# A change to a kernel

A Trainium2 kernel in Tile. Each change is traced through the code before it is run; then its result is given, and at the end why.

## The reference

~~~python
import numpy as np
import jax
import jax.numpy as jnp
def _softmax(x, axis=-1):
    return jax.nn.softmax(x, axis=axis)
def _gelu(x):
    return jax.nn.gelu(x, approximate=True)
def _silu(x):
    return jax.nn.silu(x)
def _sigmoid(x):
    return jax.nn.sigmoid(x)
def _layernorm(x, axis=-1, eps=1e-05):
    m = jnp.mean(x, axis=axis, keepdims=True)
    v = jnp.var(x, axis=axis, keepdims=True)
    return (x - m) / jnp.sqrt(v + eps)
def _scatter_add(tgt, idx, src, axis=0):
    return tgt.at[idx].add(src)
def _segment_sum(src, seg, n):
    return jax.ops.segment_sum(src, seg, n)
kernel_name = 'mk_adaln_d1_jaxref_r8_7e6d00'
def setup_inputs(seed: int=0):
    np.random.seed(seed)
    _w = jnp.asarray
    def _L0_attn_setup():
        import jax, jax.numpy as jnp
        import numpy as np
        B, S, D = (8, 256, 128)
        EPS = 1e-07
        def _loc_weights(steps):
            idx = jnp.arange(steps)
            location = jnp.abs(idx[None, :] - idx[:, None]).astype(jnp.float32)
            lw = 1.0 / (location + EPS) * (location != 0).astype(jnp.float32)
            return lw
        key = jax.random.key(seed)
        kx, kw = jax.random.split(key)
        x = jax.random.normal(kx, (B, S, D), dtype=jnp.float32)
        limit = float(np.sqrt(6.0 / (D + D)))
        W = jax.random.uniform(kw, (D, D), dtype=jnp.float32, minval=-limit, maxval=limit)
        b = jnp.zeros((D,), dtype=jnp.float32)
        return {'x': x, 'W': W, 'b': b}
    _L0_attn_in = _L0_attn_setup()
    def _L0_ffn_setup():
        import jax, jax.numpy as jnp
        import numpy as np
        D_MODEL, D_FF, N_EXPERTS, TOP_K = (128, 512, 8, 2)
        BATCH, SEQ = (2, 256)
        key = jax.random.key(seed)
        ks = jax.random.split(key, 10)
        s = 0.02
        return {'x': jax.random.normal(ks[0], (BATCH, SEQ, D_MODEL), jnp.float32), 'Wg': jax.random.normal(ks[1], (D_MODEL, N_EXPERTS), jnp.float32) * s, 'W1': jax.random.normal(ks[2], (N_EXPERTS, D_MODEL, D_FF), jnp.float32) * s, 'b1': jnp.zeros((N_EXPERTS, D_FF), jnp.float32), 'W2': jax.random.normal(ks[3], (N_EXPERTS, D_FF, D_MODEL), jnp.float32) * s, 'b2': jnp.zeros((N_EXPERTS, D_MODEL), jnp.float32), 'Ws1': jax.random.normal(ks[4], (D_MODEL, D_FF), jnp.float32) * s, 'bs1': jnp.zeros((D_FF,), jnp.float32), 'Ws2': jax.random.normal(ks[5], (D_FF, D_MODEL), jnp.float32) * s, 'bs2': jnp.zeros((D_MODEL,), jnp.float32)}
    _L0_ffn_in = _L0_ffn_setup()
    _L0_c = _w((lambda *s: np.random.randn(*s).astype(np.float32) * 0.05)(8, 128))
    _L0_wmod = _w((lambda *s: np.random.randn(*s).astype(np.float32) * 0.05)(128, 6 * 128) * 128 ** (-0.5))
    _d = {'L0_attn_x': _L0_attn_in['x'], 'L0_attn_W': _L0_attn_in['W'], 'L0_attn_b': _L0_attn_in['b'], 'L0_ffn_Wg': _L0_ffn_in['Wg'], 'L0_ffn_W1': _L0_ffn_in['W1'], 'L0_ffn_b1': _L0_ffn_in['b1'], 'L0_ffn_W2': _L0_ffn_in['W2'], 'L0_ffn_b2': _L0_ffn_in['b2'], 'L0_ffn_Ws1': _L0_ffn_in['Ws1'], 'L0_ffn_bs1': _L0_ffn_in['bs1'], 'L0_ffn_Ws2': _L0_ffn_in['Ws2'], 'L0_ffn_bs2': _L0_ffn_in['bs2'], 'L0_c': _L0_c, 'L0_wmod': _L0_wmod}
    _x0 = _d['L0_attn_x']
    _d['L0_attn_x'] = jax.random.normal(jax.random.fold_in(jax.random.key(seed), 1), (8, 1024, 128), dtype=_x0.dtype)
    del _x0
    return _d
def reference(L0_attn_x, L0_attn_W, L0_attn_b, L0_ffn_Wg, L0_ffn_W1, L0_ffn_b1, L0_ffn_W2, L0_ffn_b2, L0_ffn_Ws1, L0_ffn_bs1, L0_ffn_Ws2, L0_ffn_bs2, L0_c, L0_wmod):
    def _L0_attn_ref(x, W, b):
        import jax, jax.numpy as jnp
        import numpy as np
        B, S, D = (8, 256, 128)
        EPS = 1e-07
        def _loc_weights(steps):
            idx = jnp.arange(steps)
            location = jnp.abs(idx[None, :] - idx[:, None]).astype(jnp.float32)
            lw = 1.0 / (location + EPS) * (location != 0).astype(jnp.float32)
            return lw
        steps = x.shape[1]
        x_tran = jnp.matmul(x, W) + b
        weights = jnp.einsum('bsd,btd->bst', x_tran, x)
        lw = _loc_weights(steps)
        weights = jnp.exp(jnp.tanh(weights * lw))
        off_diag = 1.0 - jnp.eye(steps, dtype=weights.dtype)
        weights = weights * off_diag
        weights = weights / (jnp.sum(weights, axis=-1, keepdims=True) + EPS)
        return jnp.matmul(weights, x)
    def _L0_ffn_ref(x, Wg, W1, b1, W2, b2, Ws1, bs1, Ws2, bs2):
        import jax, jax.numpy as jnp
        import numpy as np
        D_MODEL, D_FF, N_EXPERTS, TOP_K = (128, 512, 8, 2)
        BATCH, SEQ = (2, 256)
        B, S, D = x.shape
        xf = x.reshape(B * S, D)
        T = B * S
        logits = xf @ Wg
        top_vals, top_idx = jax.lax.top_k(logits, TOP_K)
        top_w = jax.nn.softmax(top_vals, axis=-1)
        combine = jnp.zeros((T, N_EXPERTS), x.dtype).at[jnp.arange(T)[:, None], top_idx].add(top_w)
        h = jax.nn.relu(jnp.einsum('td,edf->tef', xf, W1) + b1)
        sparse = jnp.einsum('te,tef,efd->td', combine, h, W2)
        sparse = sparse + combine @ b2
        shared = jax.nn.relu(xf @ Ws1 + bs1) @ Ws2 + bs2
        out = sparse + shared
        return out.reshape(B, S, D)
    x = L0_attn_x
    mod = (_silu(L0_c) @ L0_wmod).reshape(L0_c.shape[0], 6, 1, -1)
    sa, ca, ga, sb, cb, gb = (mod[:, 0], mod[:, 1], mod[:, 2], mod[:, 3], mod[:, 4], mod[:, 5])
    ga = (2 * (ga >= 0) - 1) * jnp.maximum(jnp.abs(ga), 0.25)
    gb = (2 * (gb >= 0) - 1) * jnp.maximum(jnp.abs(gb), 0.25)
    h = _layernorm(x, axis=-1) * (1 + ca) + sa
    x = x + ga * _L0_attn_ref(h, L0_attn_W, L0_attn_b)
    h = _layernorm(x, axis=-1) * (1 + cb) + sb
    x = x + gb * _L0_ffn_ref(h, L0_ffn_Wg, L0_ffn_W1, L0_ffn_b1, L0_ffn_W2, L0_ffn_b2, L0_ffn_Ws1, L0_ffn_bs1, L0_ffn_Ws2, L0_ffn_bs2)
    return x
_drawn_inputs = setup_inputs
def setup_inputs(seed=0):
    import zlib
    import numpy as np
    out = dict(_drawn_inputs(seed))
    spreads = {'L0_attn_b': (0.0, 0.8),
     'L0_ffn_b1': (0.0, 0.8),
     'L0_ffn_b2': (0.0, 0.462),
     'L0_ffn_bs1': (0.0, 0.8),
     'L0_ffn_bs2': (0.0, 0.336)}
    factors = {'L0_attn_W': 8.0,
     'L0_ffn_Wg': 2.872,
     'L0_ffn_W1': 5.207,
     'L0_ffn_W2': 4.073,
     'L0_ffn_Ws1': 3.706,
     'L0_ffn_Ws2': 2.849}
    for name, (base, spread) in spreads.items():
        noise = np.random.default_rng([zlib.crc32(name.encode()), seed]).standard_normal(out[name].shape)
        drawn = base * np.exp(spread * noise) if base else spread * noise
        out[name] = jnp.asarray(drawn.astype(out[name].dtype))
    for name, factor in factors.items():
        out[name] = (out[name] * factor).astype(out[name].dtype)
    return out
~~~

## The kernel

This version passes the check below.

~~~python
from contextlib import ExitStack
import concourse.bass as bass
import concourse.tile as tile
from concourse import mybir
from concourse.masks import make_identity
from concourse._compat import with_exitstack
F32 = mybir.dt.float32
F32R = mybir.dt.float32r
BF16 = mybir.dt.bfloat16
I32 = mybir.dt.int32
AF = mybir.ActivationFunctionType
ALU = mybir.AluOpType
AX = mybir.AxisListType
PSUM = bass.MemoryType.PSUM
DRAM = bass.MemoryType.DRAM
LN_EPS = 1e-5
ATT_EPS = 1e-7
FLOOR = 0.25
LOWEST = -3.0e38
MAGIC = 0x5F3759DF
NOWHERE = 1 << 20
@with_exitstack
def kernel_body(
    ctx: ExitStack,
    tc: tile.TileContext,
    x: bass.AP,
    W: bass.AP,
    b_attn: bass.AP,
    Wg: bass.AP,
    W1: bass.AP,
    b1: bass.AP,
    W2: bass.AP,
    b2: bass.AP,
    Ws1: bass.AP,
    bs1: bass.AP,
    Ws2: bass.AP,
    bs2: bass.AP,
    c: bass.AP,
    wmod: bass.AP,
    out: bass.AP,
):
    nc = tc.nc
    B, S, D = x.shape
    E, _, DFF = W1.shape
    P = 128
    K = 2
    assert D == P
    NB = S // P
    H = 512
    NH = S // H
    HB = H // P
    FC = DFF // P
    G = 256
    GB = G // P
    NTOK = B * S
    CAP = NTOK + G
    NT = (NTOK * K + E * (G - 1)) // G
    R = D + 2
    NROW = E * CAP + G
    O_B1, O_W2 = 2 * DFF, 2 * DFF + FC
    O_B2 = O_W2 + FC * D
    WR = O_B2 + D
    PE, POOL = mybir.EngineType.PE, mybir.EngineType.Pool
    const = ctx.enter_context(tc.tile_pool(name="const", bufs=1))
    p1 = ctx.enter_context(tc.tile_pool(name="p1", bufs=1))
    p2 = ctx.enter_context(tc.tile_pool(name="p2", bufs=2))
    p3 = ctx.enter_context(tc.tile_pool(name="p3", bufs=3))
    p4 = ctx.enter_context(tc.tile_pool(name="p4", bufs=4))
    p8 = ctx.enter_context(tc.tile_pool(name="p8", bufs=8))
    small = ctx.enter_context(tc.tile_pool(name="small", bufs=2))
    dram = ctx.enter_context(tc.tile_pool(name="dram", bufs=1, space=DRAM))
    ps_mm = ctx.enter_context(tc.tile_pool(name="ps_mm", bufs=3, space=PSUM))
    ps_av = ctx.enter_context(tc.tile_pool(name="ps_av", bufs=3, space=PSUM))
    ps_tp = ctx.enter_context(tc.tile_pool(name="ps_tp", bufs=2, space=PSUM))
    def bank_mm(name: str):
        return ps_mm.tile([P, H], F32, tag="mm", name=name)
    def bank_av(name: str):
        return ps_av.tile([P, H], F32, tag="av", name=name)
    def bank_tp(name: str):
        return ps_tp.tile([P, H], F32, tag="tp", name=name)
    rows_d = dram.tile([NROW, R], F32, name="rows_d")
    res_d = dram.tile([NTOK * K, D], F32, name="res_d")
    wblk_d = dram.tile([E * P, WR], F32, name="wblk_d")
    mod_d = dram.tile([B, 6 * D], F32, name="mod_d")
    wblk_v = wblk_d.rearrange("(e p) c -> e p c", p=P)
    NV = E * FC + FC + 1 + B
    R_BS1, R_BA, R_C = E * FC, E * FC + FC, E * FC + FC + 1
    vrows = const.tile([NV, P], F32, name="vrows")
    nc.scalar.dma_start(vrows[R_C:NV, :], c)
    nc.scalar.dma_start(vrows[0:R_BS1, :], b1.rearrange("e (f p) -> (e f) p", p=P))
    nc.scalar.dma_start(vrows[R_BS1:R_BA, :], bs1.rearrange("(f p) -> f p", p=P))
    nc.scalar.dma_start(vrows[R_BA:R_C, :], b_attn.rearrange("(o p) -> o p", o=1))
    x1s = [const.tile([P, NB, D], F32, name=f"x1_{b}") for b in range(B)]
    def load_x(b: int):
        nc.sync.dma_start(x1s[b], x[b].rearrange("(n p) d -> p n d", p=P))
    load_x(0)
    wmod_sb = p4.tile([P, 6 * D], F32, tag="wt", name="wmod_sb")
    nc.sync.dma_start(wmod_sb, wmod)
    W_sb = p4.tile([P, D], F32, tag="sh", name="W_sb")
    nc.scalar.dma_start(W_sb, W)
    ident = const.tile([P, P], F32, name="ident")
    make_identity(nc, ident)
    offdiag = const.tile([P, P], F32, name="offdiag")
    nc.gpsimd.memset(offdiag, 1.0)
    nc.gpsimd.affine_select(
        out=offdiag,
        in_=offdiag,
        compare_op=ALU.not_equal,
        fill=0.0,
        base=0,
        pattern=[[-1, P]],
        channel_multiplier=1,
    )
    LOFF = S - P
    LN = LOFF + S
    lw = const.tile([P, LN], F32, name="lw")
    off_i = p3.tile([P, LN], I32, tag="big", name="off_i")
    nc.gpsimd.iota(off_i, pattern=[[1, LN]], base=-LOFF, channel_multiplier=-1)
    off = p3.tile([P, LN], F32, tag="big", name="off")
    nc.vector.tensor_copy(off, off_i)
    nc.vector.scalar_tensor_tensor(off, off, -1.0, off, op0=ALU.mult, op1=ALU.max)
    nc.vector.tensor_scalar_add(lw, off, ATT_EPS)
    nc.vector.reciprocal(lw, lw)
    nc.vector.scalar_tensor_tensor(lw, off, 0.0, lw, op0=ALU.not_equal, op1=ALU.mult)
    pcol = bank_tp("pcol")
    nc.tensor.transpose(pcol[:, :NV], vrows, ident[:NV, :NV])
    cols = const.tile([P, NV], F32, name="cols")
    nc.vector.tensor_copy(cols, pcol[:, :NV])
    siluT = const.tile([P, B], F32, name="siluT")
    nc.scalar.activation(siluT, cols[:, R_C:NV], AF.Exp, scale=-1.0)
    nc.vector.tensor_scalar_add(siluT, siluT, 1.0)
    nc.vector.reciprocal(siluT, siluT)
    nc.vector.tensor_mul(siluT, siluT, cols[:, R_C:NV])
    def floored(g, sgn):
        nc.vector.tensor_scalar(sgn, g, 0.0, 2.0, op0=ALU.is_ge, op1=ALU.mult)
        nc.vector.tensor_scalar_add(sgn, sgn, -1.0)
        nc.vector.scalar_tensor_tensor(g, g, -1.0, g, op0=ALU.mult, op1=ALU.max)
        nc.vector.scalar_tensor_tensor(g, g, FLOOR, sgn, op0=ALU.max, op1=ALU.mult)
    mrow = p3.tile([B, 6, D], F32, tag="hid", name="mrow")
    for j in range(2):
        pm = bank_tp(f"pm_{j}")
        nc.tensor.matmul(
            pm[:B, : 3 * D],
            siluT,
            wmod_sb[:, 3 * j * D : 3 * (j + 1) * D],
            start=True,
            stop=True,
        )
        nc.vector.tensor_copy(
            mrow[:, 3 * j : 3 * (j + 1), :].rearrange("b j d -> b (j d)"),
            pm[:B, : 3 * D],
        )
    msgn = p4.tile([B, D], F32, tag="sh", name="msgn")
    for j in (1, 4):
        nc.vector.tensor_scalar_add(mrow[:, j, :], mrow[:, j, :], 1.0)
    for j in (2, 5):
        floored(mrow[:, j, :], msgn)
    nc.sync.dma_start(mod_d, mrow.rearrange("b j d -> b (j d)"))
    mods = {}
    def load_mod(b: int):
        t = p2.tile([P, 5, D], F32, tag="mod", name=f"mod_{b}")
        nc.sync.dma_start(
            t.rearrange("p j d -> p (j d)"), mod_d[b, 0 : 5 * D].partition_broadcast(P)
        )
        mods[b] = t
    load_mod(0)
    gb = const.tile([P, B, D], F32, name="gb")
    nc.sync.dma_start(gb, mod_d[:, 5 * D : 6 * D].partition_broadcast(P))
    def split(hi, lo, src):
        nc.scalar.copy(hi, src)
        nc.vector.tensor_sub(lo, src, hi.bitcast(F32))
    W_hi = const.tile([P, D], F32R, name="W_hi")
    W_lo = const.tile([P, D], F32R, name="W_lo")
    split(W_hi, W_lo, W_sb)
    def normalize(dst, src, kind: str, name: str):
        st = small.tile([P, NB, nc.vector.BN_STATS_DIM], F32, tag=f"st{kind}", name=f"st_{name}")
        mv = small.tile([P, NB, nc.vector.BN_AGGR_DIM], F32, tag=f"mv{kind}", name=f"mv_{name}")
        for i in range(NB):
            nc.vector.bn_stats(st[:, i, :], src[:, i, :])
            nc.vector.bn_aggr(mv[:, i, :], st[:, i, :])
        v = small.tile([P, NB], F32, tag=f"v{kind}", name=f"v_{name}")
        nc.vector.tensor_scalar_add(v, mv[:, :, 1], LN_EPS)
        y = small.tile([P, NB], F32, tag=f"y{kind}", name=f"y_{name}")
        a = small.tile([P, NB], F32, tag=f"a{kind}", name=f"a_{name}")
        yi, vi = y.bitcast(I32), v.bitcast(I32)
        nc.vector.tensor_scalar(yi, vi, 1, None, op0=ALU.arith_shift_right)
        nc.vector.tensor_scalar(yi, yi, -1, MAGIC, op0=ALU.mult, op1=ALU.add)
        for _ in range(3):
            nc.vector.tensor_mul(a, y, y)
            nc.vector.scalar_tensor_tensor(a, a, -0.5, v, op0=ALU.mult, op1=ALU.mult)
            nc.vector.scalar_tensor_tensor(y, a, 1.5, y, op0=ALU.add, op1=ALU.mult)
        nc.vector.scalar_tensor_tensor(
            a, mv[:, :, 0], -1.0, y, op0=ALU.mult, op1=ALU.mult
        )
        for i in range(NB):
            nc.scalar.activation(
                dst[:, i, :],
                src[:, i, :],
                AF.Identity,
                bias=a[:, i : i + 1],
                scale=y[:, i : i + 1],
            )
    def transposed(hi, lo, src, name: str):
        n = hi.shape[-1] // P
        for g in range(0, n, HB):
            m = min(HB, n - g)
            pt = bank_tp(f"pt_{name}_{g}")
            for i in range(m):
                nc.tensor.transpose(pt[:, i * P : (i + 1) * P], src(g + i), ident)
            part = slice(g * P, (g + m) * P)
            split(hi[:, part], lo[:, part], pt[:, : m * P])
    def product3(acc, a_hi, a_lo, b_hi, b_lo):
        nc.tensor.matmul(acc, a_hi, b_hi, start=True, stop=False)
        nc.tensor.matmul(acc, a_hi, b_lo, start=False, stop=False)
        nc.tensor.matmul(acc, a_lo, b_hi, start=False, stop=True)
    hs, hTs, qTs, pavs, wts, openers = {}, {}, {}, {}, {}, {}
    QB = 3
    def norm1(b: int):
        mod = mods[b]
        h = p2.tile([P, NB, D + 1], F32, tag="h", name=f"h_{b}")
        hd = h[:, :, 0:D]
        nc.gpsimd.memset(h[:, :, D : D + 1], 1.0)
        normalize(hd, x1s[b], "a", f"a{b}")
        nc.gpsimd.tensor_mul(hd, hd, mod[:, 1:2, :].to_broadcast([P, NB, D]))
        nc.gpsimd.tensor_add(hd, hd, mod[:, 0:1, :].to_broadcast([P, NB, D]))
        hs[b] = h
    def turn_h(b: int):
        h = hs[b]
        hT = p1.tile([P, 2, S], F32R, tag="hT", name=f"hT_{b}")
        transposed(hT[:, 0, :], hT[:, 1, :], lambda i: h[:, i, 0:D], f"h{b}")
        hTs[b] = hT
    def queries(b: int):
        hT = hTs[b]
        qT = p1.tile([P, 2, S], F32R, tag="qT", name=f"qT_{b}")
        for g in range(NH):
            q = slice(g * H, (g + 1) * H)
            pq = bank_mm(f"pq_{b}_{g}")
            product3(pq, W_hi, W_lo, hT[:, 0, q], hT[:, 1, q])
            ba = cols[:, R_BA : R_BA + 1]
            nc.scalar.activation(qT[:, 0, q], pq, AF.Identity, bias=ba)
            nc.vector.scalar_tensor_tensor(
                qT[:, 1, q],
                pq,
                ba,
                qT[:, 0, q].bitcast(F32),
                op0=ALU.add,
                op1=ALU.subtract,
            )
        qTs[b] = qT
    def scores(b: int, n: int):
        hT, qT = hTs[b], qTs[b]
        wt = p4.tile([P, S], F32, tag="wt", name=f"wt_{b}_{n}")
        keys = slice(n * P, (n + 1) * P)
        for g in range(NH):
            q = slice(g * H, (g + 1) * H)
            psc = bank_mm(f"psc_{b}_{n}_{g}")
            product3(psc, hT[:, 0, keys], hT[:, 1, keys], qT[:, 0, q], qT[:, 1, q])
            l0 = g * H - n * P + LOFF
            nc.vector.tensor_mul(wt[:, q], psc, lw[:, l0 : l0 + H])
        nc.scalar.activation(wt, wt, AF.Tanh)
        nc.scalar.activation(wt, wt, AF.Exp)
        nc.vector.tensor_mul(wt[:, keys], wt[:, keys], offdiag)
        wts[b, n] = wt
    def attend(b: int, n: int):
        h, wt = hs[b], wts.pop((b, n))
        if n == 0:
            pavs[b] = [bank_av(f"pav_{b}_{i}") for i in range(0, NB, QB)]
        for i in range(NB):
            o = (i % QB) * (D + 1)
            opens = n == 0 and i % QB == 0
            with ExitStack() as after:
                if n == 0 and not opens:
                    after.enter_context(tc.issue_after(openers[b, i // QB]))
                mm = nc.tensor.matmul(
                    pavs[b][i // QB][:, o : o + D + 1],
                    wt[:, i * P : (i + 1) * P],
                    h[:, n, :],
                    start=opens,
                    stop=(n == NB - 1 and i in (QB - 1, 2 * QB - 1, NB - 1)),
                )
            if opens:
                openers[b, i // QB] = mm.ins
    def attended(b: int):
        mod, x1 = mods[b], x1s[b]
        for j, pa in enumerate(pavs.pop(b)):
            m = min(QB, NB - j * QB)
            pv = pa[:, : m * (D + 1)].rearrange("p (i d) -> p i d", d=D + 1)
            den = small.tile([P, QB], F32, tag="den", name=f"den_{b}_{j}")
            nc.vector.tensor_scalar_add(den[:, :m], pv[:, :, D], ATT_EPS)
            nc.vector.reciprocal(den[:, :m], den[:, :m])
            av = p4.tile([P, QB, D], F32, tag="sh", name=f"av_{b}_{j}")
            for i in range(m):
                nc.vector.scalar_tensor_tensor(
                    av[:, i, :],
                    pv[:, i, 0:D],
                    den[:, i : i + 1],
                    mod[:, 2, :],
                    op0=ALU.mult,
                    op1=ALU.mult,
                )
            xp = x1[:, j * QB : j * QB + m, :]
            nc.vector.tensor_add(xp, xp, av[:, :m, :])
    Wgx = const.tile([P, 2, E], F32R, name="Wgx")
    ws1 = const.tile([P, 2, DFF], F32R, name="ws1")
    ws2 = const.tile([P, FC, D], F32, name="ws2")
    rank = const.tile([P, NB, E], F32, name="rank")
    ecap = const.tile([P, NB, E], F32, name="ecap")
    before = const.tile([P, P], BF16, name="before")
    ones = const.tile([P, P], BF16, name="ones")
    cum = const.tile([P, 2, NB + 1, E], BF16, name="cum")
    bs2x = const.tile([2, G], F32R, name="bs2x")
    ones2 = const.tile([2, P], F32R, name="ones2")
    pad = const.tile([P, GB, R], F32, name="pad")
    first = const.tile([P, E], F32, name="first")
    wrow = const.tile([P, E], F32, name="wrow")
    upto = const.tile([P, E, E], F32, name="upto")
    t_f = const.tile([P, 1], F32, name="t_f")
    def row_group(ins):
        tc.add_to_no_dep_group("rows", ins)
    def row_writer(ins):
        tc.declare_no_dep(ins, group="rows", reason="each writes rows of its own")
        row_group(ins)
    def iota_f32(dst, pattern, base, mult, name: str):
        t = p4.tile(list(dst.shape), I32, tag="sh", name=name)
        nc.gpsimd.iota(t, pattern=pattern, base=base, channel_multiplier=mult)
        nc.vector.tensor_copy(dst, t)
    def routing_constants():
        Wg_sb = p4.tile([P, E], F32, tag="sh", name="Wg_sb")
        nc.sync.dma_start(Wg_sb, Wg)
        split(Wgx[:, 0, :], Wgx[:, 1, :], Wg_sb)
        iota_f32(rank, [[0, NB], [-1, E]], E, 0, "rank_i")
        iota_f32(ecap, [[0, NB], [CAP, E]], 0, 0, "ecap_i")
        iota_f32(first, [[CAP, E]], -E * CAP, G, "first_i")
        iota_f32(wrow, [[P, E]], 0, 0, "wrow_i")
        iota_f32(t_f, [[0, 1]], 0, 1, "t_i")
        nc.gpsimd.memset(upto, 1.0)
        nc.gpsimd.affine_select(
            out=upto,
            in_=upto,
            compare_op=ALU.is_ge,
            fill=0.0,
            base=0,
            pattern=[[1, E], [-1, E]],
            channel_multiplier=0,
        )
        nc.gpsimd.memset(ones, 1.0)
        nc.gpsimd.affine_select(
            out=before,
            in_=ones,
            compare_op=ALU.is_gt,
            fill=0.0,
            base=0,
            pattern=[[1, P]],
            channel_multiplier=-1,
        )
        nc.gpsimd.memset(cum, 0.0)
        nc.gpsimd.memset(pad, 0.0)
        nc.gpsimd.memset(pad.bitcast(I32)[:, :, D : D + 1], NOWHERE)
        w = nc.sync.dma_start(
            rows_d[E * CAP : NROW, :].rearrange("(p n) d -> p n d", n=GB), pad
        )
        row_writer(w.ins)
    def mixture_constants():
        w1f = p4.tile([P, DFF], F32, tag="sh", name="ws1_f")
        nc.sync.dma_start(w1f, Ws1)
        split(ws1[:, 0, :], ws1[:, 1, :], w1f)
        nc.sync.dma_start(ws2, Ws2.rearrange("(f p) d -> p f d", p=P))
        nc.gpsimd.memset(ones2.bitcast(F32), 1.0)
        bf = p4.tile([1, G], F32, tag="sh", name="bs2_f")
        for i in range(GB):
            nc.sync.dma_start(
                bf[:, i * D : (i + 1) * D], bs2.rearrange("(o d) -> o d", o=1)
            )
        blo = p4.tile([1, G], F32R, tag="sh", name="bs2_lo")
        split(bs2x[0:1, :], blo, bf)
        nc.sync.dma_start(bs2x[1:2, :].bitcast(F32), blo.bitcast(F32))
        nc.sync.dma_start(
            wblk_v[:, :, O_B1:O_W2].rearrange("e p f -> p e f"),
            cols[:, 0:R_BS1].rearrange("p (e f) -> p e f", f=FC),
        )
        for e in range(E):
            nc.sync.dma_start(
                wblk_v[e, :, O_W2:O_B2].rearrange("p (f d) -> p f d", d=D),
                W2[e].rearrange("(f p) d -> p f d", p=P),
            )
            nc.sync.dma_start(wblk_v[e, :, O_B2:WR], b2[e].partition_broadcast(P))
            f = p4.tile([P, DFF], F32, tag="sh", name=f"w1f_{e}")
            nc.sync.dma_start(f, W1[e])
            s = p3.tile([P, 2, DFF], F32R, tag="hid", name=f"w1s_{e}")
            split(s[:, 0, :], s[:, 1, :], f)
            nc.sync.dma_start(
                wblk_v[e, :, 0:O_B1], s.rearrange("p j f -> p (j f)").bitcast(F32)
            )
    def first_of_largest(v, name: str):
        m = small.tile([P, NB], F32, tag=f"m{name[0]}", name=f"m_{name}")
        nc.vector.tensor_reduce(m, v, AX.X, ALU.max)
        oh = small.tile([P, NB, E], F32, tag=f"oh{name[0]}", name=f"oh_{name}")
        nc.vector.tensor_tensor(
            oh, v, m.unsqueeze(2).to_broadcast([P, NB, E]), ALU.is_equal
        )
        nc.vector.tensor_mul(oh, oh, rank)
        r = small.tile([P, NB], F32, tag="r", name=f"r_{name}")
        nc.vector.tensor_reduce(r, oh, AX.X, ALU.max)
        nc.vector.tensor_tensor(
            oh, oh, r.unsqueeze(2).to_broadcast([P, NB, E]), ALU.is_equal
        )
        return m, oh
    h2Ts, sts, lgTs, picks, plis = {}, {}, {}, {}, {}
    def norm2(b: int):
        mod = mods[b]
        st = p1.tile([P, NB, K, R], F32, tag="stage", name=f"stage_{b}")
        hd = st[:, :, 0, 0:D]
        normalize(hd, x1s[b], "f", f"f{b}")
        nc.vector.tensor_mul(hd, hd, mod[:, 4:5, :].to_broadcast([P, NB, D]))
        nc.vector.tensor_add(hd, hd, mod[:, 3:4, :].to_broadcast([P, NB, D]))
        nc.scalar.copy(st[:, :, 1, 0:D], hd)
        nc.gpsimd.iota(
            st.bitcast(I32)[:, :, :, D],
            pattern=[[K * P, NB], [1, K]],
            base=b * S * K,
            channel_multiplier=K,
        )
        sts[b] = st
    def turn_m(b: int):
        st = sts[b]
        h2T = p3.tile([P, 2, S], F32R, tag="big", name=f"h2T_{b}")
        transposed(h2T[:, 0, :], h2T[:, 1, :], lambda i: st[:, i, 0, 0:D], f"m{b}")
        h2Ts[b] = h2T
    def logits(b: int):
        h2T = h2Ts[b]
        lgTs[b] = []
        for g in range(NH):
            q = slice(g * H, (g + 1) * H)
            pgT = bank_tp(f"pgT_{b}_{g}")[: 2 * E, :]
            for j in range(2):
                nc.tensor.matmul(
                    pgT,
                    Wgx.rearrange("p j e -> p (j e)"),
                    h2T[:, j, q],
                    start=(j == 0),
                    stop=(j == 1),
                )
            lg = p4.tile([2 * E, H], F32, tag="sh", name=f"lgT_{b}_{g}")
            nc.scalar.copy(lg, pgT)
            lgTs[b].append(lg)
    def pick(b: int):
        lgT = lgTs.pop(b)
        plg = bank_tp(f"plg_{b}")[:, : NB * 2 * E].rearrange("p (n e) -> p n e", e=2 * E)
        for i in range(NB):
            nc.tensor.transpose(
                plg[:, i, :],
                lgT[i // HB][:, (i % HB) * P : (i % HB + 1) * P],
                ident[: 2 * E, : 2 * E],
            )
        lg = small.tile([P, NB, E], F32, tag="lg", name=f"lg_{b}")
        nc.scalar.copy(lg, plg[:, :, E : 2 * E])
        nc.vector.tensor_add(lg, plg[:, :, 0:E], lg)
        m1, oh1 = first_of_largest(lg, f"1_{b}")
        nc.vector.scalar_tensor_tensor(lg, oh1, LOWEST, lg, op0=ALU.mult, op1=ALU.add)
        m2, oh2 = first_of_largest(lg, f"2_{b}")
        ohs = small.tile([P, NB, E], BF16, tag="ohs", name=f"ohs_{b}")
        nc.vector.tensor_add(ohs, oh1, oh2)
        cm, nx = cum[:, b % 2], cum[:, (b + 1) % 2]
        for i in range(NB):
            nc.vector.tensor_add(cm[:, i + 1, :], cm[:, i, :], ohs[:, i, :])
        nc.vector.tensor_copy(nx[:, 0, :], cm[:, NB, :])
        st = sts[b]
        w1, w2 = st[:, :, 0, D + 1], st[:, :, 1, D + 1]
        nc.vector.tensor_sub(m2, m2, m1)
        nc.scalar.activation(m2, m2, AF.Exp)
        nc.vector.tensor_scalar_add(m1, m2, 1.0)
        nc.vector.reciprocal(w1, m1)
        nc.vector.tensor_mul(w2, m2, w1)
        picks[b] = oh1, oh2, ohs
    def place(b: int):
        oh1, oh2, ohs = picks.pop(b)
        cm = cum[:, b % 2]
        ppl = bank_tp(f"ppl_{b}")[:, : NB * E]
        nc.tensor.matmul(
            ppl, before, ohs.rearrange("p n e -> p (n e)"), start=True, stop=False
        )
        nc.tensor.matmul(
            ppl, ones, cm[:, 0:NB, :].rearrange("p n e -> p (n e)"), start=False, stop=True
        )
        pl = small.tile([P, NB, E], F32, tag="pl", name=f"pl_{b}")
        nc.vector.tensor_add(pl, ppl.rearrange("p (n e) -> p n e", e=E), ecap)
        plf = small.tile([P, NB, K], F32, tag="plf", name=f"plf_{b}")
        pk = small.tile([P, NB, E], F32, tag="pk", name=f"pk_{b}")
        for k, oh in enumerate((oh1, oh2)):
            nc.vector.tensor_mul(pk, pl, oh)
            nc.vector.tensor_reduce(plf[:, :, k], pk, AX.X, ALU.add)
        pli = small.tile([P, NB, K], I32, tag="pli", name=f"pli_{b}")
        nc.vector.tensor_copy(pli, plf)
        plis[b] = pli
    def scatter(b: int, blocks):
        st, pli = sts[b], plis[b]
        for i in blocks:
            for k in range(K):
                s = nc.gpsimd.indirect_dma_start(
                    out=rows_d,
                    out_offset=bass.IndirectOffsetOnAxis(ap=pli[:, i, k : k + 1], axis=0),
                    in_=st[:, i, k, :],
                    in_offset=None,
                    bounds_check=NROW - 1,
                    oob_is_err=False,
                )
                row_writer(s.ins)
    def full_tiles(b: int):
        return max(0, -((E * (G - 1) - K * S * (b + 1)) // G))
    tabs, started = {}, {}
    tile_stage = []
    def table(b: int, n: int):
        last = b == B - 1
        assert n <= P
        pn = bank_tp(f"pn_{b}")[:, :E]
        nc.tensor.matmul(pn, ones, cum[:, (b + 1) % 2, 0, :], start=True, stop=True)
        def vec(tag: str, dt=F32, w: int = E):
            return small.tile([P, w], dt, tag=f"t_{tag}", name=f"t_{tag}_{b}")
        cnt = vec("cnt")
        nc.vector.tensor_copy(cnt, pn)
        if last:
            ends = vec("ends", I32)
            nc.vector.tensor_add(ends, cnt, ecap[:, 0, :])
            for e in range(E):
                r = nc.sync.value_load(
                    ends[0:1, e : e + 1], min_val=e * CAP, max_val=e * CAP + NTOK
                )
                w = nc.sync.dma_start(
                    rows_d[bass.ds(r, G), :].rearrange("(p n) d -> p n d", n=GB), pad
                )
                row_writer(w.ins)
        ni = vec("ni", I32)
        nc.vector.tensor_scalar_add(ni, cnt, float(G - 1 if last else 0))
        nc.vector.tensor_scalar(
            ni, ni, G.bit_length() - 1, None, op0=ALU.arith_shift_right
        )
        left = vec("left")
        nc.vector.tensor_copy(left, ni)
        done = started.get("done")
        if done is not None:
            nc.vector.tensor_sub(left, left, done)
        ee = small.tile([P, E, E], F32, tag="t_ee", name=f"t_ee_{b}")
        nc.vector.tensor_mul(ee, upto, left.unsqueeze(1).to_broadcast([P, E, E]))
        end = vec("end")
        nc.vector.tensor_reduce(end, ee, AX.X, ALU.add)
        beg = vec("beg")
        nc.vector.tensor_sub(beg, end, left)
        here, past = vec("here"), vec("past")
        nc.vector.tensor_scalar(here, beg, t_f, None, op0=ALU.is_le)
        nc.vector.tensor_scalar(past, end, t_f, None, op0=ALU.is_le)
        nc.vector.tensor_sub(here, here, past)
        row = vec("row")
        if done is None:
            nc.vector.tensor_scalar_mul(row, beg, -1.0)
        else:
            nc.vector.tensor_sub(row, done, beg)
        nc.vector.scalar_tensor_tensor(
            row, row, float(G), first, op0=ALU.mult, op1=ALU.add
        )
        nc.vector.tensor_mul(row, row, here)
        sel = vec("sel", F32, 2)
        nc.vector.tensor_reduce(sel[:, 0:1], row, AX.X, ALU.add)
        nc.vector.tensor_scalar_add(sel[:, 0:1], sel[:, 0:1], float(E * CAP))
        nc.vector.tensor_mul(here, here, wrow)
        nc.vector.tensor_reduce(sel[:, 1:2], here, AX.X, ALU.add)
        tt = vec("tt", I32, 2)
        nc.vector.tensor_copy(tt, sel)
        if not last:
            new = vec("new")
            nc.vector.tensor_scalar(new, beg, -1.0, float(n), op0=ALU.mult, op1=ALU.add)
            nc.vector.scalar_tensor_tensor(
                new, new, 0.0, left, op0=ALU.max, op1=ALU.min
            )
            if done is not None:
                nc.vector.tensor_add(new, new, done)
            started["done"] = new
        for i in range(n):
            tabs[len(tile_stage)] = tt, i
            tile_stage.append(b)
    xrs, wbs, rhTs, hids = {}, {}, {}, {}
    XR = [(p8, "xr")] * 8
    WB = [(p3, "wb")] * 3
    XR_END = XR + [(p2, "h")] * 2
    WB_END = WB + [(p1, "hT"), (p1, "qT"), (p1, "stage")]
    def fetch_rows(t: int):
        tt, i = tabs[t]
        r = nc.sync.value_load(tt[i : i + 1, 0:1], min_val=0, max_val=E * CAP)
        bufs = XR_END if tile_stage[t] == B - 1 else XR
        pool, tag = bufs[t % len(bufs)]
        xr = pool.tile([P, GB, R], F32, tag=tag, name=f"xr_{t}")
        w = nc.sync.dma_start(
            xr, rows_d[bass.ds(r, G), :].rearrange("(p n) d -> p n d", n=GB)
        )
        row_group(w.ins)
        xrs[t] = xr
    def fetch_weights(t: int):
        tt, i = tabs[t]
        r = nc.sync.value_load(tt[i : i + 1, 1:2], min_val=0, max_val=(E - 1) * P)
        bufs = WB_END if tile_stage[t] == B - 1 else WB
        pool, tag = bufs[t % len(bufs)]
        wb = pool.tile([P, WR], F32R, tag=tag, name=f"wb_{t}")
        nc.sync.dma_start(wb.bitcast(F32), wblk_d[bass.ds(r, P), :])
        wbs[t] = wb
    def turn(t: int):
        hT = p4.tile([P, 2, G], F32R, tag="rhT", name=f"rhT_{t}")
        xr = xrs[t]
        transposed(hT[:, 0, :], hT[:, 1, :], lambda i: xr[:, i, 0:D], f"r{t}")
        rhTs[t] = hT
    def up(name: str, w, hT_hi, hT_lo, bias):
        hid = p3.tile([P, FC, G], F32, tag="hid", name=f"hid_{name}")
        for f in range(0, FC, 2):
            pu = bank_mm(f"pu_{name}_{f}").rearrange("p (k g) -> p k g", k=2)
            for k in range(2):
                fs = slice((f + k) * P, (f + k + 1) * P)
                product3(pu[:, k, :], w[:, 0, fs], w[:, 1, fs], hT_hi, hT_lo)
            for k in range(2):
                nc.scalar.activation(
                    hid[:, f + k, :], pu[:, k, :], AF.Relu, bias=bias(f + k)
                )
        return hid
    def down(acc, hid, w, opened: bool):
        for i in range(GB):
            o = slice(i * P, (i + 1) * P)
            for f in range(FC):
                nc.tensor.matmul(
                    acc[:, o],
                    hid[:, f, o],
                    w[:, f, :],
                    start=(f == 0 and not opened),
                    stop=(f == FC - 1 and (i == GB - 1 or not opened)),
                )
    def up_routed(t: int):
        hT, wb = rhTs.pop(t), wbs[t]
        hids[t] = up(
            f"r{t}",
            wb[:, 0:O_B1].rearrange("p (j f) -> p j f", j=2),
            hT[:, 0, :],
            hT[:, 1, :],
            lambda f: wb.bitcast(F32)[:, O_B1 + f : O_B1 + f + 1],
        )
    def down_routed(t: int):
        xr, hid, wf = xrs.pop(t), hids.pop(t), wbs.pop(t).bitcast(F32)
        pd = bank_tp(f"pd_r{t}")[:, :G]
        down(pd, hid, wf[:, O_W2:O_B2].rearrange("p (f d) -> p f d", d=D), False)
        y = p3.tile([P, GB, D], F32, tag="ry", name=f"ry_{t}")
        nc.vector.tensor_add(
            y,
            pd.rearrange("p (i d) -> p i d", d=D),
            wf[:, O_B2:WR].unsqueeze(1).to_broadcast([P, GB, D]),
        )
        nc.vector.tensor_mul(
            y, y, xr[:, :, D + 1 : D + 2].to_broadcast([P, GB, D])
        )
        for i in range(GB):
            s = nc.gpsimd.indirect_dma_start(
                out=res_d,
                out_offset=bass.IndirectOffsetOnAxis(
                    ap=xr.bitcast(I32)[:, i, D : D + 1], axis=0
                ),
                in_=y[:, i, :],
                in_offset=None,
                bounds_check=NTOK * K - 1,
                oob_is_err=False,
            )
            tc.declare_no_dep(s.ins, group="res", reason="each writes rows of its own")
            tc.add_to_no_dep_group("res", s.ins)
    def up_shared(b: int, r: int):
        h2T = h2Ts[b]
        q = slice(r * G, (r + 1) * G)
        hids[b, r] = up(
            f"s{b}_{r}",
            ws1,
            h2T[:, 0, q],
            h2T[:, 1, q],
            lambda f: cols[:, R_BS1 + f : R_BS1 + f + 1],
        )
    def down_shared(b: int, r: int):
        pd = bank_tp(f"pd_s{b}_{r}")[:, :G]
        nc.tensor.matmul(pd, ones2, bs2x, start=True, stop=False)
        down(pd, hids.pop((b, r)), ws2, True)
        t = p3.tile([P, GB, D], F32, tag="ry", name=f"sh_{b}_{r}")
        nc.vector.tensor_mul(
            t,
            pd.rearrange("p (i d) -> p i d", d=D),
            gb[:, b : b + 1, :].to_broadcast([P, GB, D]),
        )
        xp = x1s[b][:, r * GB : (r + 1) * GB, :]
        nc.gpsimd.tensor_add(xp, xp, t)
    units = []
    at = {"unit": 0, "rows": 0, "weights": 0, "turn": 0, "down": 0}
    def share(b: int):
        units.extend((b, r) for r in range(S // G))
    def tiles(n: int):
        k = sum(1 for u in units if isinstance(u, int))
        units.extend(range(k, k + n))
    def ahead(what: str, upto: int, do, ready):
        while at[what] < min(upto, len(units)):
            u = units[at[what]]
            if isinstance(u, int):
                if not ready(u):
                    break
                do(u)
            at[what] += 1
    def fetch():
        i = at["unit"]
        ahead("rows", i + 5, fetch_rows, lambda t: t in tabs)
        ahead("weights", i + 4, fetch_weights, lambda t: t in tabs)
    def fill(n: int):
        for _ in range(n):
            i = at["unit"]
            fetch()
            ahead("turn", i + 3, turn, lambda t: t in xrs)
            if i < len(units):
                u = units[i]
                up_routed(u) if isinstance(u, int) else up_shared(*u)
                at["unit"] += 1
            if at["down"] < i:
                u = units[at["down"]]
                down_routed(u) if isinstance(u, int) else down_shared(*u)
                at["down"] += 1
    def combine(b: int):
        x1 = x1s[b]
        y = p3.tile([P, NB, K, D], F32, tag="big", name=f"res_{b}")
        src = res_d[b * S * K : (b + 1) * S * K, :]
        nc.sync.dma_start(
            y.rearrange("p n k d -> p n (k d)"),
            src.rearrange("(n p k) d -> p n (k d)", p=P, k=K),
        )
        u = y[:, :, 0, :]
        nc.gpsimd.tensor_add(u, u, y[:, :, 1, :])
        nc.vector.tensor_mul(u, u, gb[:, b : b + 1, :].to_broadcast([P, NB, D]))
        nc.vector.tensor_add(u, u, x1)
        nc.sync.dma_start(out[b].rearrange("(n p) d -> p n d", p=P), u)
    with tc.manual_schedule(engines={PE, POOL}):
        norm1(0)
        turn_h(0)
        queries(0)
        routing_constants()
        mixture_constants()
        sent = 0
        for b in range(B):
            if b + 1 < B:
                load_x(b + 1)
                load_mod(b + 1)
            if b >= 2:
                share(b - 2) if b < B - 1 else None
            steps = {}
            if b:
                late = 2 if b <= 2 else 0
                steps = {
                    0: [norm2],
                    2 + late: [turn_m],
                    3 + late: [logits],
                    4 + late: [pick],
                    5 + late: [place],
                }
            rate = 0 if b < 2 else (0.5 if b == 2 else 1.3)
            owed = 0.0
            for n in range(NB + 2):
                if n < NB:
                    scores(b, n)
                if n == NB and b + 1 < B:
                    turn_h(b + 1)
                if n == NB + 1 and b + 1 < B:
                    queries(b + 1)
                if n >= 2:
                    attend(b, n - 2)
                if n == 1 and b >= 3:
                    k = full_tiles(b - 2) - sent
                    table(b - 2, k)
                    tiles(k)
                    sent += k
                for f in steps.get(n, ()):
                    f(b - 1)
                if n == 3 and b + 1 < B:
                    norm1(b + 1)
                if b and n >= 7:
                    scatter(b - 1, range((n - 7) * 3, min(NB, (n - 6) * 3)))
                owed += rate
                fill(int(owed))
                owed -= int(owed)
            attended(b)
        b = B - 1
        norm2(b)
        k = full_tiles(b - 1) - sent
        table(b - 1, k)
        tiles(k)
        sent += k
        fill(4)
        turn_m(b)
        fill(1)
        logits(b)
        fill(1)
        pick(b)
        fill(2)
        place(b)
        scatter(b, range(NB))
        fill(len(units) - at["unit"])
        table(b, NT - sent)
        tiles(NT - sent)
        for b in range(B - 3, B):
            share(b)
        fill(len(units) + 1 - at["unit"])
        for b in range(B):
            combine(b)
_INS = [
    "L0_attn_x",
    "L0_attn_W",
    "L0_attn_b",
    "L0_ffn_Wg",
    "L0_ffn_W1",
    "L0_ffn_b1",
    "L0_ffn_W2",
    "L0_ffn_b2",
    "L0_ffn_Ws1",
    "L0_ffn_bs1",
    "L0_ffn_Ws2",
    "L0_ffn_bs2",
    "L0_c",
    "L0_wmod",
]
_OUTS = [((8, 1024, 128), "float32")]
def kernel(**inputs):
    import numpy as _np
    import concourse.bacc as _bacc
    import concourse.tile as _tile
    from concourse import mybir as _mybir
    from concourse.bass_utils import run_bass_kernel_spmd as _run
    nc = _bacc.Bacc("TRN2", target_bir_lowering=False, num_devices=1)
    arrays, args = {}, []
    for name in _INS:
        a = _np.ascontiguousarray(inputs[name])
        arrays[f"in_{name}_dram"] = a
        args.append(nc.dram_tensor(f"in_{name}_dram", a.shape, _mybir.dt.from_np(a.dtype), kind="ExternalInput").ap())
    for i, (shape, dtype) in enumerate(_OUTS):
        dt = _mybir.dt.from_np(_np.dtype(dtype))
        args.append(nc.dram_tensor(f"out_{i}_dram", shape, dt, kind="ExternalOutput").ap())
    with _tile.TileContext(nc) as tc:
        kernel_body(tc, *args)
    r = _run(nc, [arrays], core_ids=[0])
    got = tuple(r.results[0][f"out_{i}_dram"] for i in range(len(_OUTS)))
    return got[0]
~~~

## The check

Each version is built for the chip and then run in the instruction-level simulator with its race detector on. The run must end, and the outputs must be finite and agree with the reference within bounds. A version can fail by a data race, a semaphore race, a deadlock, NaN or inf, wrong values, a read of memory that it has not written, or a refusal by the build. The simulator fills memory that was never written with NaN and refuses most reads of bytes that still belong to an earlier tile. Tile gives a tile its slot at its first write; tiles of one tag take their slots in the order in which the code first writes them, while other ready work may be reordered; a deadlock over slots is found when the kernel is built.

## Change 1, to the kernel above

~~~diff
--- before.py
+++ after.py
@@ -82,6 +82,8 @@
     res_d = dram.tile([NTOK * K, D], F32, name="res_d")
     wblk_d = dram.tile([E * P, WR], F32, name="wblk_d")
     mod_d = dram.tile([B, 6 * D], F32, name="mod_d")
+    lw1_d = dram.tile([2 * S], F32, name="lw1_d")
+    lwx_d = dram.tile([P * 2 * S], F32, name="lwx_d")
     wblk_v = wblk_d.rearrange("(e p) c -> e p c", p=P)
     NV = E * FC + FC + 1 + B
     R_BS1, R_BA, R_C = E * FC, E * FC + FC, E * FC + FC + 1
@@ -113,15 +115,26 @@
     )
     LOFF = S - P
     LN = LOFF + S
-    lw = const.tile([P, LN], F32, name="lw")
-    off_i = p3.tile([P, LN], I32, tag="big", name="off_i")
-    nc.gpsimd.iota(off_i, pattern=[[1, LN]], base=-LOFF, channel_multiplier=-1)
-    off = p3.tile([P, LN], F32, tag="big", name="off")
+    LW = 2 * S
+    LC = LW // P
+    off_i = p4.tile([P, LC], I32, tag="sh", name="off_i")
+    nc.gpsimd.iota(off_i, pattern=[[1, LC]], base=-S, channel_multiplier=LC)
+    off = p4.tile([P, LC], F32, tag="sh", name="off")
+    lw1 = p4.tile([P, LC], F32, tag="sh", name="lw1")
     nc.vector.tensor_copy(off, off_i)
     nc.vector.scalar_tensor_tensor(off, off, -1.0, off, op0=ALU.mult, op1=ALU.max)
-    nc.vector.tensor_scalar_add(lw, off, ATT_EPS)
-    nc.vector.reciprocal(lw, lw)
-    nc.vector.scalar_tensor_tensor(lw, off, 0.0, lw, op0=ALU.not_equal, op1=ALU.mult)
+    nc.vector.tensor_scalar_add(lw1, off, ATT_EPS)
+    nc.vector.reciprocal(lw1, lw1)
+    nc.vector.scalar_tensor_tensor(lw1, off, 0.0, lw1, op0=ALU.not_equal, op1=ALU.mult)
+    nc.scalar.dma_start(lw1_d.rearrange("(p c) -> p c", c=LC), lw1)
+    nc.scalar.dma_start(
+        lwx_d.rearrange("(p w) -> p w", w=LW), lw1_d.partition_broadcast(P)
+    )
+    lw = const.tile([P, LN], F32, name="lw")
+    nc.scalar.dma_start(
+        lw,
+        lwx_d[P : P + P * (LW - 1)].rearrange("(p w) -> p w", w=LW - 1)[:, 0:LN],
+    )
     pcol = bank_tp("pcol")
     nc.tensor.transpose(pcol[:, :NV], vrows, ident[:NV, :NV])
     cols = const.tile([P, NV], F32, name="cols")
@@ -136,6 +149,13 @@
         nc.vector.tensor_scalar_add(sgn, sgn, -1.0)
         nc.vector.scalar_tensor_tensor(g, g, -1.0, g, op0=ALU.mult, op1=ALU.max)
         nc.vector.scalar_tensor_tensor(g, g, FLOOR, sgn, op0=ALU.max, op1=ALU.mult)
+    sbc = p4.tile([P, P], F32, tag="sh", name="sbc")
+    nc.vector.tensor_copy(sbc, siluT[:, 0:1].to_broadcast([P, P]))
+    pm0 = bank_tp("pm0")[:, : 2 * D]
+    nc.tensor.matmul(pm0, sbc, wmod_sb[:, 0 : 2 * D], start=True, stop=True)
+    mod0 = p4.tile([P, 2, D], F32, tag="sh", name="mod0")
+    nc.vector.tensor_copy(mod0[:, 0, :], pm0[:, 0:D])
+    nc.vector.tensor_scalar_add(mod0[:, 1, :], pm0[:, D : 2 * D], 1.0)
     mrow = p3.tile([B, 6, D], F32, tag="hid", name="mrow")
     for j in range(2):
         pm = bank_tp(f"pm_{j}")
@@ -216,13 +236,14 @@
     hs, hTs, qTs, pavs, wts, openers = {}, {}, {}, {}, {}, {}
     QB = 3
     def norm1(b: int):
-        mod = mods[b]
+        mod = mods[b] if b else mod0
+        eng = nc.gpsimd if b else nc.vector
         h = p2.tile([P, NB, D + 1], F32, tag="h", name=f"h_{b}")
         hd = h[:, :, 0:D]
         nc.gpsimd.memset(h[:, :, D : D + 1], 1.0)
         normalize(hd, x1s[b], "a", f"a{b}")
-        nc.gpsimd.tensor_mul(hd, hd, mod[:, 1:2, :].to_broadcast([P, NB, D]))
-        nc.gpsimd.tensor_add(hd, hd, mod[:, 0:1, :].to_broadcast([P, NB, D]))
+        eng.tensor_mul(hd, hd, mod[:, 1:2, :].to_broadcast([P, NB, D]))
+        eng.tensor_add(hd, hd, mod[:, 0:1, :].to_broadcast([P, NB, D]))
         hs[b] = h
     def turn_h(b: int):
         h = hs[b]
@@ -408,7 +429,7 @@
     h2Ts, sts, lgTs, picks, plis = {}, {}, {}, {}, {}
     def norm2(b: int):
         mod = mods[b]
-        st = p1.tile([P, NB, K, R], F32, tag="stage", name=f"stage_{b}")
+        st = p2.tile([P, NB, K, R], F32, tag="stage", name=f"stage_{b}")
         hd = st[:, :, 0, 0:D]
         normalize(hd, x1s[b], "f", f"f{b}")
         nc.vector.tensor_mul(hd, hd, mod[:, 4:5, :].to_broadcast([P, NB, D]))
@@ -581,7 +602,7 @@
     XR = [(p8, "xr")] * 8
     WB = [(p3, "wb")] * 3
     XR_END = XR + [(p2, "h")] * 2
-    WB_END = WB + [(p1, "hT"), (p1, "qT"), (p1, "stage")]
+    WB_END = WB + [(p1, "hT"), (p1, "qT"), (p2, "stage"), (p2, "stage")]
     def fetch_rows(t: int):
         tt, i = tabs[t]
         r = nc.sync.value_load(tt[i : i + 1, 0:1], min_val=0, max_val=E * CAP)
@@ -731,6 +752,8 @@
         nc.vector.tensor_mul(u, u, gb[:, b : b + 1, :].to_broadcast([P, NB, D]))
         nc.vector.tensor_add(u, u, x1)
         nc.sync.dma_start(out[b].rearrange("(n p) d -> p n d", p=P), u)
+    quota = {1: 2, 2: 4, 3: 8, 4: 10, 5: 10, 6: 10, 7: 8}
+    held = {3: 6, 4: 6, 5: 6, 6: 7, 7: 7}
     with tc.manual_schedule(engines={PE, POOL}):
         norm1(0)
         turn_h(0)
@@ -742,20 +765,16 @@
             if b + 1 < B:
                 load_x(b + 1)
                 load_mod(b + 1)
-            if b >= 2:
-                share(b - 2) if b < B - 1 else None
-            steps = {}
-            if b:
-                late = 2 if b <= 2 else 0
-                steps = {
-                    0: [norm2],
-                    2 + late: [turn_m],
-                    3 + late: [logits],
-                    4 + late: [pick],
-                    5 + late: [place],
-                }
-            rate = 0 if b < 2 else (0.5 if b == 2 else 1.3)
-            owed = 0.0
+            steps = {4: turn_m, 5: logits, 6: pick, 7: place} if b else {}
+            if b == 1:
+                share(0)
+                share(1)
+            elif 3 <= b < B - 2:
+                tiles(held[b])
+                share(b - 1)
+            elif b >= B - 2:
+                tiles(held[b])
+            lo = 8 if b == 1 else 0
             for n in range(NB + 2):
                 if n < NB:
                     scores(b, n)
@@ -765,28 +784,33 @@
                     queries(b + 1)
                 if n >= 2:
                     attend(b, n - 2)
+                if n == 0 and b:
+                    norm2(b - 1)
                 if n == 1 and b >= 3:
                     k = full_tiles(b - 2) - sent
                     table(b - 2, k)
-                    tiles(k)
                     sent += k
-                for f in steps.get(n, ()):
-                    f(b - 1)
+                if n in steps:
+                    steps[n](b - 1)
                 if n == 3 and b + 1 < B:
                     norm1(b + 1)
-                if b and n >= 7:
-                    scatter(b - 1, range((n - 7) * 3, min(NB, (n - 6) * 3)))
-                owed += rate
-                fill(int(owed))
-                owed -= int(owed)
+                if b and n >= 8:
+                    scatter(b - 1, range((n - 8) * 3, (n - 7) * 3))
+                if b > 1 and n == 0:
+                    scatter(b - 2, range(6, NB))
+                if b and n >= lo:
+                    m = NB + 2 - lo
+                    k = quota[b] * (n - lo + 1) // m - quota[b] * (n - lo) // m
+                    fill(k)
             attended(b)
         b = B - 1
         norm2(b)
+        scatter(b - 1, range(6, NB))
         k = full_tiles(b - 1) - sent
         table(b - 1, k)
-        tiles(k)
         sent += k
-        fill(4)
+        tiles(sent - sum(1 for u in units if isinstance(u, int)))
+        fill(5)
         turn_m(b)
         fill(1)
         logits(b)
~~~

### Trace

1. The hunks, in the diff's order.
 - DRAM tiles `lw1_d` [2048] and `lwx_d` [262144] are added.
 - `lw` is no longer computed at full width. It comes from a 16-column table through DRAM. `off_i`, `off` and `lw1` move from tag "big" to "sh".
 - `sbc`, `pm0` (tag "tp") and `mod0` (tag "sh") are added.
 - `norm1(0)` reads `mod0` and works on `nc.vector`.
 - `stage` moves from `p1` to `p2`, and `WB_END` gains a second stage entry.
 - `quota` and `held` replace `rate`. Shared units, routed tiles, scatters and the tail are reordered.

2. Is `lw` the same matrix? Before, lw[p,j] held f(j − 896 − p). Now flat entry i of `lw1_d` is f(i − 1024), because the iota gives −1024 + 16p + c. `lwx_d` repeats that row 128 times. The load reads 128 + 2047p + j = 2048p + (128 − p + j), and with j ≤ 1919 the column lies in 1..2047. The value is f(j − 896 − p), as before. The slice ends at 128 + 128·2047 = 262144, exactly the tile's size. At distance 0, 1e7 is multiplied by `not_equal` = 0, so the entry is finite.

3. Who orders the three DMAs? Each reads a tile that the previous one wrote. The Trainium skill's DMA page says one queue does not order a DMA that reads what an earlier DMA wrote, and a semaphore wait is needed. Here `lw1_d` and `lwx_d` are ordinary tracked tiles, outside any no-dep group, so Tile places those waits, as it does for `mod_d`. A one-dimensional DRAM tile is new; `rearrange` and `partition_broadcast` on tracked views occur elsewhere, and the destination and source are both [128, 2048].

4. `mod0`: `sbc[k,m]` = silu[k,0], so `pm0[m,n]` = sum over k of silu[k,0]·wmod[k,n], the same row on all 128 partitions. The 256 fp32 columns fit one bank. Columns 0:128 are sa and 128:256 are ca with 1.0 added, matching `mod[:, 0:1]` as addend and `mod[:, 1:2]` as factor. `mods[0]` is still loaded for `attended(0)` and `norm2(0)`. VectorE reads PSUM and writes SBUF fp32, which is legal.

5. Does "sh", with four slots, cycle? First writes run W_sb, off_i, off, lw1, sbc, mod0, msgn, Wg_sb, rank_i, ecap_i. Even under strict rotation, `sbc` waits for the split of W_sb, which needs nothing from `sbc`. `ecap_i` waits for `norm1(0)`, which stands before `routing_constants` on Pool and needs no constant from it. No cycle arises.

6. Space, since stage adds 8·2·130·4 = 8320 bytes per partition. In bytes, rounded to 32:
 - const: x1 32768, lw 7680, gb 4096, ws1 4096, ws2 2048, vrows, ident and offdiag 1536, W_hi and W_lo 1024, bs2x 1024, pad 1056, ones2 512, the rest 1952, sum 57792.
 - p1: 16384. p2: 5120 + 8256 + 16640 = 30016.
 - p3: 24576 + 12288 + 20064 + 3072 = 60000. p4: 16384 + 8192 + 8192 = 32768.
 - p8: 8448. small: 2·3008 = 6016.
 The total is 211424. The SBUF page gives about 208 KiB usable, so about 1,400 bytes remain. It fits narrowly.

7. Units by hand. `full_tiles` gives 9, 17, 25, 33, 41, 49 for b = 1..6, and NT = 71.
 - b=1: eight shared units; fills at n=8 and n=9 take (0,0) and (0,1), after `turn_m(0)` at n=4.
 - b=2: four fills at n=2, 4, 7, 9 take (0,2), (0,3), (1,0), (1,1). `turn_m(1)` at n=4 precedes (1,0).
 - b=3: units 8..13 are tiles 0..5, then share(2). Eight fills from n=1 take (1,2), (1,3), t0..t5. `table(1, 9)` at n=1 comes before the first fill.
 - b=4: ten fills take (2,0..3), t6..t11. `table(2, 8)` adds tabs 9..16 at n=1, and n=0 fetches only t6.
 - b=5: (3,0..3), t12..t17. b=6: (4,0..3), t18..t23. b=7: t24..t31.
 - Tail: `tiles(49 - 32)` adds t32..t48. Then 22 more and shares 5, 6, 7.
 No `rhTs.pop` meets a tile that was not turned, and each share appears once. The last `fill` takes one trip beyond `len(units)`, which flushes the lagging down unit.

8. Are all rows scattered before a tile reads them? Batch b−1 scatters blocks 0–2 at n=8, 3–5 at n=9, and 6–7 at n=0 of the next trip. `table(b - 2, k)` runs at n=1, after that. In the tail `scatter(b - 1, range(6, NB))` stands before `table(b - 1, k)`. `fetch_rows` only joins the group and does not declare its own dependencies away, so it waits on writers emitted earlier. Blocks 0..7 are each sent once.

9. Stage slots: `norm2(b-1)` at n=0 writes a new stage while `stage_{b-2}` still owes blocks 6–7. With two slots it takes the slot of `stage_{b-3}`, fully scattered a trip before. With one slot Pool's iota would precede the scatter it waits on; `bufs=2` removes that. `pli` also has two slots and is last read by the same scatters. At the end, wb_54 and wb_55 take the slots of stage_6 and stage_7, whose scatters are already emitted; 6672 bytes fit in 8320.

10. h2T has three "big" slots. h2T_3 (b=4) needs share 0 consumed, done in b=2; h2T_4 needs share 1, done in b=3; h2T_5 share 2, done in b=4; h2T_6 share 3, done in b=5; h2T_7 share 4, done in b=6. The final three stay until the tail.

11. Do the `t_tt` tables outlive their two slots? table(3) replaces table(1) in b=5, with t8 already fetched. table(5) replaces table(3) in b=7, whose last tile t24 was fetched by i=43 in b=6. table(6) replaces table(4), which covers t25..t32, yet t32 joins `units` only after table(6). So tt_6's first write must wait for the two `value_load`s of t32, which come later in code. Is this a cycle? Those loads need only tt_4 and run on sync. The waiting write is a vector copy; neither engine is in `engines={PE, POOL}`. The PE work of table(6), `pn`, is consumed by `cnt`, which does not wait on tt_6, and fill(5) uses tt_4 and tt_5. The loads can therefore go first, and no cycle closes. The same shape already exists in `load_mod(b + 1)`, whose slot waits for the later `norm2(b-1)`.

12. Other live sets: xr holds at most six of eight slots, rhT three of four, hid two of three. wb holds three; up(t) is preceded on PE by down(t−3), so its slot frees. lgT keeps two "sh" slots between n=5 and n=6, with no other "sh" writer between. PSUM "tp" gains one short tile before the loop.

13. Nothing found fails. The riskiest access is the delayed t32 read of table(4)'s `tt`; it closes because `nc.sync.value_load(tt[i : i + 1, 0:1], ...)` depends on nothing table(6) writes. What remains in doubt is the margin of about 1,400 bytes and the one-dimensional DRAM tiles. The forecast is a pass.

Verdict before the run: it passes the check (chance of passing: 82 in 100).

### Result

The version passed the check.

## Why change 1 passed

A near version gave wrong values:

~~~text
output 0 (8, 1024, 128): relative error 8.945e-02 (under 2e-2 is asked for); farthest at (5, 614, 47): -2.36037540435791 for -1.0615487098693848
~~~

From that version to this one:

~~~diff
--- before.py
+++ after.py
@@ -770,8 +770,8 @@
                 share(0)
                 share(1)
-            elif 3 <= b < B - 1:
+            elif 3 <= b < B - 2:
                 tiles(held[b])
                 share(b - 1)
-            elif b == B - 1:
+            elif b >= B - 2:
                 tiles(held[b])
             lo = 8 if b == 1 else 0
~~~

The most fragile point is the schedule's bookkeeping. `down_shared` ends in `nc.gpsimd.tensor_add(xp, xp, t)`, which adds into the residual in place, so each `(b, r)` unit must be queued exactly once. The code sets that rule: nothing in `share` or `fill` rejects a repeat.

In the passing version `share(0)` and `share(1)` are queued at b = 1. `elif 3 <= b < B - 2:` queues shares 2, 3 and 4 at b = 3, 4 and 5. The tail's `for b in range(B - 3, B):` queues 5, 6 and 7. Together they cover 0 to 7 without overlap, and `elif b >= B - 2:` gives b = 6 its tiles only.

The near version had `3 <= b < B - 1`, so b = 6 also ran `share(b - 1)`, that is `share(5)`, and the tail queued it again. Batch 5 then received its gated shared-expert output twice. The values stay finite, and the farthest element in the message, (5, 614, 47), lies in batch 5.

The delayed scatters are safe as well. `scatter(b - 2, range(6, NB))` at n = 0 precedes `table(b - 2, k)` at n = 1, and the second `stage` slot keeps those rows alive while `norm2(b - 1)` writes the next stage.

On a chip. No chip run of this version is shown, and a pass in the simulator leaves that open.

The trace in hindsight. The forecast was right. Step 7 decided it: by running the queue for every b it found that "each share appears once", exactly what the near version broke. One detail is false: step 1 says that `lw1` moves from tag "big", but `lw1` is a new tile, and only `off_i` and `off` move; no later step rests on it. The recount agrees: `full_tiles` 9 to 49, NT 71, 22 tiles in the last table, 211424 bytes, and columns 1..2047 in the `lw` load. Step 6 took the widths of `BN_STATS_DIM` and `BN_AGGR_DIM` without a printed value. Step 8's claim that `fetch_rows` waits on earlier writers, and step 11's that sync may run t32's loads ahead of tt_6's write, rested on the builder's behaviour. The pass settles the doubts left in step 13 for the checker: the space margin and the one-dimensional DRAM tiles build, and no slot deadlock arises.

To carry over. When a change moves work units between a loop and its tail, list the units queued on every trip and in the tail and check that each in-place add is queued exactly once.
